# Graph layer with mean-aggregated edge messages, self transform, layer norm and residual

A Trainium2 kernel in raw Bass, and a series of changes to it. Each change is traced through the code, then its result is given.

The kernel normalizes 125-partition blocks of `x` into `h_f32`, splits them into fp16 high and low parts, and sums source rows per destination window by multiplying them with edge-count matrices in `slab`. Edges are taken in groups of `G = 120` steps, each cut into 24 units of five, with fewer units in the last group; VectorE builds one-hots, TensorE counts and multiplies, ScalarE copies counts out of PSUM, and GpSimd gathers edge chunks and scatters finished rows. A last phase runs `self_batches` for the self term, reloads the aggregate, and applies ReLU, layer norm, scale, offset and residual per block of `last_blocks`. Every engine runs its own instruction stream in one block, and only the named semaphores order them. Many buffers alternate by group parity, and their reuse is guarded by running counts such as `main_mm` and `sums_ready`.

## The inputs

The reference program's inputs, by name, type and shape:

~~~text
x: float32 [6250, 128]
src: int32 [200000]
dst: int32 [200000]
L0_gnn_W_msg: float32 [128, 128]
L0_gnn_W_self: float32 [128, 128]
L0_gnn_b_self: float32 [128]
L0_gnn_gamma: float32 [128]
L0_gnn_beta: float32 [128]
~~~

## The kernel

This version passes the check below. Parts that the changes do not touch are left out, as marked.

~~~python
import numpy as np
import concourse.bass as bass
import concourse.mybir as mybir
from concourse.alu_op_type import AluOpType as ALU
ACT = mybir.ActivationFunctionType
F32 = mybir.dt.float32
F16 = mybir.dt.float16
I32 = mybir.dt.int32
U32 = mybir.dt.uint32
EPS = 1e-5
MAGIC = float(3 << 22)
HSCALE = 4096.0
SKIP = float(1 << 18)
def build_layer(nc, x, src, dst, w_msg, w_self, b_self, gamma, beta, out):
    N, D = x.shape
    E = src.shape[0]
    NP = 125
    NT = N // NP
    EC = 125
    NCH = E // EC
    WIN = 2
    NWIN = -(-N // WIN)
    G = 120
    NG = -(-(NCH + NWIN - 1) // G)
    NCOL = G * WIN
    PCOL = 256
    PC = NP + NP % 2
    MC = NT * WIN
    US = 5
    UPG = G // US
    UPB = 4
    BS = UPB * US
    BPG = UPG // UPB
    RING = 3
    CB = 3
    CP = 100
    CI = NCH // CP
    BT = 10
    NB = NT // BT
    FREE_UNITS = 2
    LU = -(-(NCH + NWIN - 1 - (NG - 1) * G) // US)
    LG = LU * US
    SLOT_STEP = 64
    CH = CI // 2
    ROW = 2 * EC
    assert NP * NT == N and EC * NCH == E and CP * CI == NCH and NG % 2 == 0 and BT * NB == NT
    assert MC * US <= 512 and UPG % UPB == 0 and BPG % RING == 0 and NCOL <= PCOL and UPG % CB == 0 and 0 < LU < UPG and NT <= SLOT_STEP and CI % 2 == 0
    agg_rows = nc.dram_tensor("agg_rows", [N, D], F32, kind="Internal").ap()
    cont_rows = nc.dram_tensor("cont_rows", [NG, G], F32, kind="Internal").ap()
    chunk_rows = nc.dram_tensor("chunk_rows", [NCH, ROW], F32, kind="Internal").ap()
    def sb(name, shape, dt):
        return nc.alloc_sbuf_tensor(name, shape, dt)
    def ps(name, shape, dt=F32):
        return nc.alloc_psum_tensor(name, shape, dt)
    def sem(name):
        return nc.alloc_semaphore(name)
    last_blocks = [(t, BT) for t in range(0, NT - BT, BT)] + [(NT - BT, BT // 2), (NT - BT // 2, BT // 2)]
    LB = len(last_blocks)
    POOL_ADDS = (2, 4)
    DVE_OUT = (4, 5)
    x_f32 = sb("x_f32", [NP, NT, D], F32)
    h_f32 = sb("h_f32", [NP, NT, D], F32)
    h_hi = sb("h_hi", [NP, NT, D], F16)
    h_lo = sb("h_lo", [NP, NT, D], F16)
    slab = sb("slab", [128, 2, NT, PCOL], F16)
    agg_in = slab[0:NP].rearrange("p b t c -> p (b t c)").bitcast(F32)[:, 0:NT * D].rearrange("p (t d) -> p t d", d=D)
    oh_part = sb("oh_part", [EC, RING, BS, 128], F16)
    oh_cell = sb("oh_cell", [EC, RING, BS, MC], F16)
    same_win = sb("same_win", [128, NG * G], F32)
    def overlay(par, a, n):
        return slab[:, par].rearrange("p t c -> p (t c)")[:, a // 2:(a + n) // 2]
    OH_G = CI * 3 * NG * 2
# ... lines 73 to 156 left out
    p_rows = ps("p_rows", [128, 4, D])
    p_tabs = p_misc[0:EC, 0:192].bitcast(F16).rearrange("p (c k) -> p c k", c=3)[:, :, 0:G]
    p_deg = p_degs[0:WIN, 0:G]
    p_degr = p_degs[0:G, 384:384 + WIN]
    x_landed = [sem(f"x_landed{b}") for b in range(NB)]
    w_landed = sem("w_landed")
    before_landed = sem("before_landed")
    dst_landed = sem("dst_landed")
    src_landed = [sem("src_landed0"), sem("src_landed1")]
    parts_f = sem("parts_f")
    parts = sem("parts")
    src_scaled = sem("src_scaled")
    packed_dst = sem("packed_dst")
# ... lines 170 to 175 left out
    iotas = sem("iotas")
    dve = sem("dve")
    consts_ready = sem("consts_ready")
    var_ready = sem("var_ready")
    std_ready = sem("std_ready")
    shift_ready = sem("shift_ready")
    h_ready = sem("h_ready")
    hi_ready = sem("hi_ready")
    lo_ready = sem("lo_ready")
    w_turned = sem("w_turned")
    w_ready = sem("w_ready")
    h_turned = sem("h_turned")
    ht_ready = sem("ht_ready")
# ... lines 189 to 233 left out
    scaled = sem("scaled")
    out_ready = [sem(f"out_ready{b}") for b in range(len(last_blocks))]
    stored = sem("stored")
    chunk_src = src.rearrange("(p i e) -> p i e", i=CI, e=EC)
    rows_packed = chunk_rows.rearrange("(p i) w -> p i w", i=CI)
    x_nodes = x.rearrange("(p t) d -> p t d", t=NT)
    out_nodes = out.rearrange("(p t) d -> p t d", t=NT)
    agg_nodes = agg_rows.rearrange("(p t) d -> p t d", t=NT)
    chunk_dst = dst.rearrange("(p i e) -> p i e", i=CI, e=EC)
    self_batches = [(t, min(4, NT - t)) for t in range(0, NT, 4)]
    BATCHES = len(self_batches)
    SUMS_AT = 1
    ROWS_AT = 2
    def turned_h(n):
        return (p_misc[:, :], p_cnt[:, 0, :])[n % 2]
    with nc.Block() as block:
        @block.sync
        def _(sp):
            with nc.allow_non_contiguous_dma(reason="one destination per partition"):
                sp.dma_start(before_last[1:CP, :], chunk_dst[0:CP - 1, CI - 1:CI, EC - 1]).then_inc(before_landed, 16)
            sp.dma_start(dst_in, chunk_dst).then_inc(dst_landed, 16)
            for h in range(2):
                i = slice(h * CH, (h + 1) * CH)
                sp.dma_start(src_in[:, i, :], chunk_src[:, i, :]).then_inc(src_landed[h], 16)
            def load_x(b):
                sp.dma_start(x_f32[:, b * BT:(b + 1) * BT, :], x_nodes[:, b * BT:(b + 1) * BT, :]).then_inc(x_landed[b], 16)
            def store_chunks(h):
                i = slice(h * CH, (h + 1) * CH)
                sp.wait_ge(packed_dst, h + 1)
                sp.wait_ge(packed_parts, h + 1)
                sp.wait_ge(packed_tiles, h + 1)
                sp.dma_start(rows_packed[:, i, :], packed[:, i, :]).then_inc(chunks_stored, 16)
            load_x(0)
            load_x(1)
            store_chunks(0)
            store_chunks(1)
            load_x(2)
            sp.dma_start(w_in[:, 0, :], w_msg).then_inc(w_landed, 16)
            sp.dma_start(w_in[:, 1, :], w_self).then_inc(w_landed, 16)
            load_x(3)
            load_x(4)
            sp.dma_start(b_bc[:, :], b_self.rearrange("(a d) -> a d", a=1).to_broadcast([NP, D])).then_inc(w_landed, 16)
            sp.dma_start(gamma_bc[:, :], gamma.rearrange("(a d) -> a d", a=1).to_broadcast([NP, D])).then_inc(w_landed, 16)
            sp.dma_start(beta_bc[:, :], beta.rearrange("(a d) -> a d", a=1).to_broadcast([NP, D])).then_inc(w_landed, 16)
            sp.wait_ge(cont_turned, 1)
            sp.dma_start(cont_rows, cont_t[:, :]).then_inc(cont_stored, 16)
            sp.wait_ge(cont_stored, 16)
            sp.wait_ge(gathered[0], 16)
            sp.wait_ge(gathered[1], 16)
            sp.dma_start(same_win[:, :], cont_rows.rearrange("(a g) k -> a (g k)", a=1).to_broadcast([128, NG * G])).then_inc(same_landed, 16)
            sp.wait_ge(zero_ready, 1)
            sp.dma_start(agg_nodes, zero_row[:, :].unsqueeze(1).to_broadcast([NP, NT, D])).then_inc(zeroed, 16)
            sp.wait_ge(scattered[0], 16 * WIN * NG // 2)
            sp.wait_ge(scattered[1], 16 * WIN * NG // 2)
            for b, (t0, k) in enumerate(last_blocks):
                t = slice(t0, t0 + k)
                sp.dma_start(agg_in[:, t, :], agg_nodes[:, t, :]).then_inc(agg_landed[b], 16)
            for b, (t0, k) in enumerate(last_blocks):
                t = slice(t0, t0 + k)
                sp.wait_ge(out_ready[b], 1)
                sp.dma_start(out_nodes[:, t, :], agg_in[:, t, :]).then_inc(stored, 16)
            sp.wait_ge(stored, 16 * LB)
        @block.gpsimd
        def _(gp):
# ... lines 298 to 305 left out
            def await_count(sem, value):
                gp.wait_ge(sem, value)
                gp.sem_inc(pool_waits, 1)
            def gather(par, i):
                await_count(col_copied, i)
                gp.indirect_dma_start(out=edge_rows[:, par, :], out_offset=None, in_=chunk_rows,
                                      in_offset=bass.IndirectOffsetOnAxis(ap=chunk_col[:, par, :], axis=0),
                                      bounds_check=NCH - 1, oob_is_err=False).then_inc(gathered[par], 16)
            def copy_cols(par, col):
                gp.tensor_copy(chunk_col[:, par, :], chunk_of[:, col]).then_inc(col_copied, 1)
            NOPS = 3
            def make_codes(par, col, n_gathered, p0, n_turned):
                gp.tensor_copy(slot_col[:, par, :], slot_base[:, col]).then_inc(pool, 1)
                await_count(gathered[par], n_gathered)
                await_count(pool, p0 + 1)
                gp.tensor_scalar(slot_f[:, :], edge_rows[:, par, 0:EC], slot_col[:, par, :], WIN + 1.0, ALU.subtract, ALU.min).then_inc(pool, 1)
                if n_turned is not None:
                    await_count(tabs_mm, n_turned)
                await_count(pool, p0 + 2)
                gp.tensor_scalar(codes[:, 1, :], slot_f[:, :], 0.0, None, ALU.max).then_inc(pool, 1)
                await_count(pool, p0 + 3)
                gp.tensor_tensor(codes[:, 0, :], codes[:, 1, :], edge_halves[:, par, 3 * EC:4 * EC], ALU.add).then_inc(codes_ready, 1)
            def scatter(par, col, n_rows, n_copied, steps=G):
                if n_copied is not None:
                    await_count(scattered[par], n_copied)
                gp.tensor_copy(node_col[:, par, :], node_of[:, col, :]).then_inc(node_copied, 1)
                await_count(node_copied, n_rows)
                await_count(rows_ready, n_rows)
                for q in range(WIN):
                    gp.indirect_dma_start(out=agg_rows, out_offset=bass.IndirectOffsetOnAxis(ap=node_col[0:steps, par, q:q + 1], axis=0),
                                          in_=rows[0:steps, par, q, :], in_offset=None,
                                          bounds_check=N - 1, oob_is_err=False).then_inc(scattered[par], 16)
            def group(g, i, par, slots=True, fetch=True, code=True, store=True, first_store=False, steps=G):
                if slots:
                    await_count(tabs_ready, g + 1)
                    if not (isinstance(g, int) and g == 0):
                        await_count(deg_mm, g)
                    for r in range(WIN):
                        last = gp.tensor_scalar(slot_oh[:, r, :], tabs[:, par, 2, :, 0], r + 1.0, None, ALU.is_equal)
                    last.then_inc(slot_ready, 1)
                if fetch:
                    copy_cols(par, one(g + 2))
                    gather(par, g + 3)
                if code:
                    par1 = 1 - par
                    make_codes(par1, one(g + 1), 16 * (i + 1 + par), NOPS * (g + 1), g + 1)
                if store:
                    scatter(1 - par, g - 3, g - 2, None if first_store else 16 * WIN * (i - 2 + par), steps)
            def one(a):
                return bass.ds(a, 1)
# ... lines 356 to 358 left out
            gp.wait_ge(chunks_ready, 1)
            copy_cols(0, slice(0, 1))
            copy_cols(1, slice(1, 2))
            gp.wait_ge(chunks_stored, 32)
            gather(0, 1)
            gather(1, 2)
            gp.wait_ge(windows_ready, 1)
            make_codes(0, slice(0, 1), 16, 0, None)
            def high_part(b):
                t = slice(b * BT, (b + 1) * BT)
                gp.wait_ge(h_ready, BT * (b + 1))
                gp.tensor_copy(h_hi[:, t, :], h_f32[:, t, :]).then_inc(hi_ready, 1)
            def low_part(b):
                t = slice(b * BT, (b + 1) * BT)
                gp.wait_ge(hi_ready, b + 1)
                gp.tensor_tensor(h_lo[:, t, :], h_f32[:, t, :], h_hi[:, t, :], ALU.subtract).then_inc(lo_ready, 1)
            def add_beta(b):
                t = slice(b * BT, (b + 1) * BT)
                gp.wait_ge(h_ready, BT * (b + 1))
                gp.tensor_tensor(x_f32[:, t, :], x_f32[:, t, :], beta_bc[:, :].unsqueeze(1).to_broadcast([NP, BT, D]), ALU.add).then_inc(xb_ready, 1)
            group(0, 0, 0, store=False)
            low_part(0)
            low_part(1)
            low_part(2)
            gp.wait_ge(nodes_ready, 1)
            gp.wait_ge(zeroed, 16)
            gp.wait_ge(w_landed, 80)
            group(1, 0, 1, store=False)
            high_part(3)
            low_part(3)
            high_part(4)
            low_part(4)
            group(2, 1, 0, store=False)
            add_beta(0)
            add_beta(1)
            group(3, 1, 1, first_store=True)
            add_beta(2)
# ... lines 396 to 404 left out
            for g in range(NG, NG + 3):
                group(g, g // 2, g % 2, slots=False, fetch=False, code=False, steps=LG if g == NG + 2 else G)
            def add_self(b):
                t0, k = last_blocks[b]
                t = slice(t0, t0 + k)
                gp.wait_ge(agg_landed[b], 16)
                gp.wait_ge(self_ready, -(-(t0 + k) // 4))
                gp.tensor_tensor(agg_in[:, t, :], agg_in[:, t, :], h_f32[:, t, :], ALU.add).then_inc(o_ready[b], 1)
            def add_x(b):
                t0, k = last_blocks[b]
                t = slice(t0, t0 + k)
                gp.wait_ge(scaled, b + 1)
                gp.tensor_tensor(agg_in[:, t, :], agg_in[:, t, :], x_f32[:, t, :], ALU.add).then_inc(out_ready[b], 1)
            gp.wait_ge(xb_ready, NB)
            for b in POOL_ADDS:
# ... lines 420 to 424 left out
        def _(act):
            def turn_codes(g, par=0):
                act.wait_ge(tabs_mm, g + 1)
                if not isinstance(g, int) or g >= 2:
                    act.wait_ge(onehots_ready, BPG * (g - 1))
                    act.wait_ge(slot_ready, g - 1)
                act.activation(tabs[:, par, :, :, :], p_tabs.unsqueeze(3).to_broadcast([EC, 3, G, 2]), ACT.Copy).then_inc(tabs_ready, 1)
            def first_std(b):
                t = slice(b * BT, (b + 1) * BT)
                act.wait_ge(var_ready, b + 1)
                act.activation(std[:, t], mv[:, t, 1], ACT.Sqrt, scale=HSCALE ** -2).then_inc(std_ready, 1)
            def tile_ln(b, j0, n):
                act.wait_ge(shift_ready, b + 1)
                for j in range(b * BT + j0, b * BT + j0 + n):
                    act.activation(h_f32[:, j, :], x_f32[:, j, :], ACT.Relu, scale=rstd[:, j:j + 1], bias=shift[:, j:j + 1]).then_inc(h_ready, 1)
            def high_part(b):
                t = slice(b * BT, (b + 1) * BT)
                act.wait_ge(h_ready, BT * (b + 1))
                act.activation(h_hi[:, t, :], h_f32[:, t, :], ACT.Copy).then_inc(hi_ready, 1)
            def first_ln(b):
                first_std(b)
                tile_ln(b, 0, BT)
                high_part(b)
# ... lines 448 to 451 left out
            for h in range(2):
                i = slice(h * CH, (h + 1) * CH)
                act.wait_ge(src_landed[h], 16)
                act.activation(part_f[:, i, :], src_in[:, i, :], ACT.Copy, scale=1.0 / NT, bias=-(NT - 1) / 2.0 / NT).then_inc(parts_f, 1)
                act.wait_ge(parts_f, h + 1)
                act.activation(src_f[:, i, :], src_in[:, i, :], ACT.Copy, scale=1.0 / SLOT_STEP).then_inc(src_scaled, 1)
            for h in range(2):
                i = slice(h * CH, (h + 1) * CH)
                act.wait_ge(parts, h + 1)
                act.activation(packed_h[:, i, 0, :], part_r[:, i, :], ACT.Copy).then_inc(packed_parts, 1)
            first_ln(0)
            act.wait_ge(w_turned, 1)
            act.activation(wm_t[:, :], p_rows[:, 0, :], ACT.Copy, scale=1.0 / HSCALE).then_inc(w_ready, 1)
            act.activation(ws_t[:, :], p_rows[:, 1, :], ACT.Copy, scale=1.0 / HSCALE).then_inc(w_ready, 1)
            turn_codes(0)
            first_ln(1)
            first_ln(2)
            def filler(g, u):
                if g == 0 and u == 2:
                    first_std(3)
                if g == 0 and u == 5:
                    first_std(4)
                if g == 0 and 6 <= u < 6 + BT:
                    tile_ln(3, u - 6, 1)
                if g == 1 and u < BT:
                    tile_ln(4, u, 1)
            def group(g, par, counts=True, codes_next=True, has_rows=True, guard_rows=True, units=UPG, steps=G):
                rows_at = 19 if units == UPG else units - 1
                for u in range(units):
                    if counts:
                        act.wait_ge(counts_mm, UPG * g + u + 1)
                        if u == 0 and (not isinstance(g, int) or g >= 2):
                            act.wait_ge(main_mm, g - 1)
                        act.activation(slab[:, par, :, u * US * WIN:(u + 1) * US * WIN],
                                       p_cnt[:, u % CB, 0:US * MC].rearrange("p (t c) -> p t c", t=NT), ACT.Copy).then_inc(slab_written, 1)
                    if isinstance(g, int) and g < 2:
                        filler(g, u)
                    if u == 13 and codes_next:
                        turn_codes(g + 1, 1 - par)
                    if u == rows_at and has_rows:
                        act.wait_ge(rows_mm, g - 1)
                        act.wait_ge(deg_ready, g - 1)
                        if guard_rows:
                            act.wait_ge(scattered[par], 8 * WIN * (g - par) - 16 * WIN)
                        for q in range(WIN):
                            last = act.activation(rows[0:steps, par, q, :], p_rows[0:steps, q, :], ACT.Copy, scale=deg_inv[0:steps, g - 2, q:q + 1])
                        last.then_inc(rows_ready, 1)
            group(0, 0, has_rows=False)
            group(1, 1, has_rows=False)
            group(2, 0, guard_rows=False)
            group(3, 1, guard_rows=False)
            with act.Fori(2, NG // 2 - 1) as i:
                group(2 * i, 0)
                group(2 * i + 1, 1)
            group(NG - 2, 0)
            group(NG - 1, 1, codes_next=False, units=LU)
            for n, (t, k) in enumerate(self_batches):
                act.wait_ge(h_turned, n + 1)
                if n >= 2:
                    act.wait_ge(self_mm, n - 1)
                act.activation(h_t[:, n % 2, 0:k, :], turned_h(n).rearrange("p (t e) -> p t e", t=4)[:, 0:k, 0:NP], ACT.Copy).then_inc(ht_ready, 1)
                if n == 0:
                    group(NG, 0, counts=False, codes_next=False)
                if n == ROWS_AT:
                    group(NG + 1, 1, counts=False, codes_next=False, steps=LG)
            def relu(b):
                t0, k = last_blocks[b]
                t = slice(t0, t0 + k)
                act.wait_ge(o_ready[b], 1)
                act.activation(agg_in[:, t, :], agg_in[:, t, :], ACT.Relu).then_inc(o_relu, 1)
            relu(0)
            for b, (t0, k) in enumerate(last_blocks):
                t = slice(t0, t0 + k)
                act.wait_ge(var_ready, NB + b + 1)
                act.activation(std[:, t], mv[:, t, 1], ACT.Sqrt).then_inc(std_ready, 1)
                if b + 1 < LB:
                    relu(b + 1)
                act.wait_ge(shift_ready, NB + b + 1)
                for j in range(t0, t0 + k):
                    last = act.activation(agg_in[:, j, :], agg_in[:, j, :], ACT.Identity, scale=rstd[:, j:j + 1], bias=shift[:, j:j + 1])
                last.then_inc(normed, 1)
        @block.vector
        def _(v):
            done = [0]
            def own(ins):
                done[0] += 1
                ins.then_inc(dve, 1)
                v.wait_ge(dve, done[0])
            def bn_of(tiles, t0, k=BT):
                for j in range(k):
                    last = v.bn_stats(stats[:, j, :], tiles[:, t0 + j, :])
                own(last)
            def aggr_of(t0, k=BT):
                for j in range(k):
                    last = v.bn_aggr(mv[:, t0 + j, :], stats[:, j, :])
                own(last)
                v.tensor_scalar(mv[:, t0:t0 + k, 1], mv[:, t0:t0 + k, 1], EPS, None, ALU.add).then_inc(var_ready, 1)
            def stats_of(tiles, t0, k=BT):
                bn_of(tiles, t0, k)
                aggr_of(t0, k)
            def first_stats(b):
                v.wait_ge(x_landed[b], 16)
                stats_of(x_f32, b * BT)
            def shifts_of(n, t0, k=BT):
                t = slice(t0, t0 + k)
                v.wait_ge(std_ready, n + 1)
                own(v.reciprocal(rstd[:, t], std[:, t]))
                v.scalar_tensor_tensor(out=shift[:, t], in0=mv[:, t, 0], scalar=-1.0, in1=rstd[:, t], op0=ALU.mult, op1=ALU.mult).then_inc(shift_ready, 1)
            v.wait_ge(iotas, 6)
            v.tensor_copy(iota_k[:, :], iota_g[:, :])
# ... lines 562 to 580 left out
            own(v.scalar_tensor_tensor(out=n_steps[:, :], in0=wins[:, 1, :], scalar=1.0, in1=wins[:, 0, :], op0=ALU.add, op1=ALU.subtract))
            v.tensor_tensor_scan(steps_inc[:, :], ones[0:CP, 0:CI], n_steps[:, :], 0.0, ALU.mult, ALU.add).then_inc(inc_ready, 1)
            own(v.scalar_tensor_tensor(out=jump[:, :], in0=wins[:, 0, :], scalar=-1.0, in1=wins[:, 2, :], op0=ALU.add, op1=ALU.subtract))
            own(v.tensor_scalar(jump_f[:, :], jump[:, :], 1.0 / 64, MAGIC, ALU.mult, ALU.add))
# ... lines 585 to 593 left out
            def round_parts(h):
                i = slice(h * CH, (h + 1) * CH)
                v.wait_ge(parts_f, h + 1)
                v.tensor_scalar(part_r[:, i, :], part_f[:, i, :], MAGIC, MAGIC, ALU.add, ALU.subtract).then_inc(parts, 1)
            def pack_tiles(h):
                i = slice(h * CH, (h + 1) * CH)
                v.wait_ge(src_scaled, h + 1)
                v.wait_ge(parts, h + 1)
                v.scalar_tensor_tensor(out=packed_h[:, i, 1, :], in0=part_r[:, i, :], scalar=-float(NT) / SLOT_STEP, in1=src_f[:, i, :],
                                       op0=ALU.mult, op1=ALU.add).then_inc(packed_tiles, 1)
            round_parts(0)
            v.tensor_tensor(oh_k[:, :, :].rearrange("p i (c e) -> p i c e", e=2),
                            iota_k[:, :].rearrange("p (c e) -> p c e", e=2).unsqueeze(1).to_broadcast([CP, CI, G // 2, 2]),
                            start_k2[:, :, :].unsqueeze(2).to_broadcast([CP, CI, G // 2, 2]), ALU.is_equal)
            own(v.tensor_tensor(oh_g[:, :, 0, :], iota_g[:, 0:NG].unsqueeze(1).to_broadcast([CP, CI, NG]),
                                start_g[:, :].unsqueeze(2).to_broadcast([CP, CI, NG]), ALU.is_equal))
            v.tensor_tensor(oh_g[:, :, 1, :], oh_g[:, :, 0, :], jump_hi[:, :].unsqueeze(2).to_broadcast([CP, CI, NG]), ALU.mult)
            v.tensor_tensor(oh_g[:, :, 2, :], oh_g[:, :, 0, :], jump_lo[:, :].unsqueeze(2).to_broadcast([CP, CI, NG]), ALU.mult).then_inc(oh_steps, 1)
            pack_tiles(0)
            round_parts(1)
            v.wait_ge(marks_mm, 1)
            v.tensor_copy(marks[:, 0, :], p_misc[0:G, 0:NG])
            own(v.tensor_copy(marks_lo[:, :], p_misc[0:G, 2 * NG:3 * NG]))
            v.scalar_tensor_tensor(out=marks[:, 1, :], in0=p_misc[0:G, NG:2 * NG], scalar=64.0, in1=marks_lo[:, :],
                                   op0=ALU.mult, op1=ALU.add).then_inc(marks_ready, 1)
            pack_tiles(1)
            v.wait_ge(marks_ready, 1)
            v.tensor_scalar(cont[:, :], marks[:, 1, :], -1.0, None, ALU.is_equal).then_inc(cont_ready, 1)
            v.wait_ge(cont_ready, 1)
            v.wait_ge(consts_ready, 1)
            v.tensor_scalar(cont_skip[:, 0:NG], cont[:, :], SKIP, None, ALU.mult)
            v.wait_ge(prefix_mm, 1)
            totals = p_rows[0:G, 0, 0:2 * NG].rearrange("p (h g) -> p h g", h=2)
            within = p_rows[0:G, 1, 0:2 * NG].rearrange("p (h g) -> p h g", h=2)
            v.tensor_tensor_scan(tot_scan[:, 0, :], ones[0:G, 0:NG], totals[:, 0, :], 0.0, ALU.mult, ALU.add)
            own(v.tensor_tensor_scan(tot_scan[:, 1, :], ones[0:G, 0:NG], totals[:, 1, :], 0.0, ALU.mult, ALU.add))
            own(v.tensor_tensor(tot_ex[:, :, :], tot_scan[:, :, :], totals, ALU.subtract))
            own(v.tensor_tensor(prefix[:, :, :], tot_ex[:, :, :], within, ALU.add))
            v.tensor_scalar(chunk_of[:, :], prefix[:, 0, :], -1.0, None, ALU.add).then_inc(chunks_ready, 1)
            own(v.tensor_tensor(window[:, :], prefix[:, 1, :], step_no[:, :], ALU.add))
            v.tensor_scalar(slot_base[:, :], window[:, :], float(WIN), -1.0, ALU.mult, ALU.add).then_inc(windows_ready, 1)
            v.wait_ge(cont_mm, 1)
            v.tensor_copy(cont_t[:, :], p_degs[0:NG, 0:G]).then_inc(cont_turned, 1)
            v.wait_ge(nodes_mm, 1)
            own(v.scalar_tensor_tensor(out=node_base[:, :], in0=window[:, :], scalar=float(WIN), in1=p_misc[0:G, 0:NG], op0=ALU.mult, op1=ALU.add))
            for r in range(WIN):
                last = v.tensor_scalar(node_of[:, :, r], node_base[:, :], float(r), None, ALU.add)
            last.then_inc(nodes_ready, 1)
            first_stats(0)
            v.wait_ge(x_landed[1], 16)
            bn_of(x_f32, BT)
            shifts_of(0, 0 * BT)
            aggr_of(BT)
            first_stats(2)
            shifts_of(1, 1 * BT)
            def filler(n):
                if n == 0:
                    first_stats(3)
                    shifts_of(2, 2 * BT)
                if n == 1:
                    first_stats(4)
                    shifts_of(3, 3 * BT)
                if n == 4:
                    shifts_of(4, 4 * BT)
            def group(g, par, build=True, join=True, first_join=False, units=UPG, width=G):
                if build:
                    v.wait_ge(tabs_ready, g + 1)
                scan_at, max_at, inv_at, join_at = (12, 16, 20, 16) if units == UPG else (4, units - 1, units - 1, 5)
                for u in range(units):
                    if build and u % UPB == 0:
                        n = u // UPB
                        r = n % RING
                        if not (isinstance(g, int) and g == 0 and n < RING):
                            v.wait_ge(counts_mm, UPG * g + u + UPB * (1 - RING))
                        bs = min(BS, (units - u) * US)
                        k = slice(u * US, u * US + bs)
                        v.tensor_tensor(oh_part[:, r, 0:bs, 0:PC].rearrange("p s (c e) -> p s c e", e=2),
                                        iota_part[:, 0:PC].rearrange("p (c e) -> p c e", e=2).unsqueeze(1).to_broadcast([EC, bs, PC // 2, 2]),
                                        tabs[:, par, 0, k, :].unsqueeze(2).to_broadcast([EC, bs, PC // 2, 2]), ALU.is_equal)
                        v.tensor_tensor(oh_cell[:, r, 0:bs, :].rearrange("p s (c e) -> p s c e", e=2),
                                        iota_cell[:, :].rearrange("p (c e) -> p c e", e=2).unsqueeze(1).to_broadcast([EC, bs, MC // 2, 2]),
                                        tabs[:, par, 1, k, :].unsqueeze(2).to_broadcast([EC, bs, MC // 2, 2]), ALU.is_equal).then_inc(onehots_ready, 1)
                    if isinstance(g, int) and g == 0 and u % UPB == 0:
                        filler(u // UPB)
                    if build and u == scan_at:
                        v.wait_ge(deg_mm, g + 1)
                        first = isinstance(g, int) and g == 0
                        if first:
                            v.wait_ge(same_landed, 16)
                        if not first:
                            v.wait_ge(deg_scanned, g)
                        if not (isinstance(g, int) and g <= 1):
                            v.wait_ge(degr_mm, g - 1)
                        v.tensor_tensor_scan(deg_scan[:, par, :], same_win[0:WIN, at(g)], p_deg,
                                             0.0 if first else deg_scan[:, 1 - par, G - 1:G], ALU.mult, ALU.add).then_inc(deg_scanned, 1)
                    if u == join_at and join:
                        v.wait_ge(main_mm, g - 1)
                        if not first_join:
                            v.wait_ge(sums_ready, g - 2)
                            if not (isinstance(g, int) and g == 3):
                                v.wait_ge(rows_mm, g - 3)
                        for r4 in range(WIN):
                            c = slice(r4, width * WIN, WIN)
                            last = v.tensor_tensor_scan(sums[:, par, c], same_win[:, bass.ds((g - 2) * G, width)], p_main[:, par, c],
                                                        0.0 if first_join else sums[:, 1 - par, NCOL - WIN + r4:NCOL - WIN + r4 + 1],
                                                        ALU.mult, ALU.add)
                        last.then_inc(sums_ready, 1)
                    if build and u == max_at:
                        v.wait_ge(degr_mm, g + 1)
                        if not (isinstance(g, int) and g == 0):
                            v.wait_ge(deg_ready, g)
                        v.tensor_scalar(deg_max[:, :], p_degr, 1.0, None, ALU.max).then_inc(deg_max_done, 1)
                    if build and u == inv_at:
                        v.wait_ge(deg_max_done, g + 1)
                        v.reciprocal(deg_inv[:, g, :], deg_max[:, :]).then_inc(deg_ready, 1)
            def at(g):
                return bass.ds(g * G, G)
# ... lines 711 to 718 left out
            group(NG - 1, 1, units=LU)
            group(NG, 0, build=False)
            def add_bias(n):
                t, k = self_batches[n]
                v.wait_ge(self_mm, n + 1)
                v.tensor_tensor(h_f32[:, t:t + k, :], p_cnt[0:NP, 1 + n % 2, 0:k * D].rearrange("p (t d) -> p t d", d=D),
                                b_bc[:, :].unsqueeze(1).to_broadcast([NP, k, D]), ALU.add).then_inc(self_ready, 1)
            v.wait_ge(w_landed, 80)
            for n in range(BATCHES):
                if n == SUMS_AT:
                    group(NG + 1, 1, build=False, width=LG)
                add_bias(n)
            def add_self(b):
                t0, k = last_blocks[b]
                t = slice(t0, t0 + k)
                v.wait_ge(agg_landed[b], 16)
                v.wait_ge(self_ready, -(-(t0 + k) // 4))
                v.tensor_tensor(agg_in[:, t, :], agg_in[:, t, :], h_f32[:, t, :], ALU.add).then_inc(o_ready[b], 1)
            def finish(b):
                t0, k = last_blocks[b]
                t = slice(t0, t0 + k)
                v.wait_ge(normed, b + 1)
                v.tensor_tensor(agg_in[:, t, :], agg_in[:, t, :], gamma_bc[:, :].unsqueeze(1).to_broadcast([NP, k, D]), ALU.mult).then_inc(scaled, 1)
                if b in DVE_OUT:
                    v.wait_ge(xb_ready, NB)
                    v.wait_ge(scaled, b + 1)
                    v.tensor_tensor(agg_in[:, t, :], agg_in[:, t, :], x_f32[:, t, :], ALU.add).then_inc(out_ready[b], 1)
            for b in range(2):
                if b not in POOL_ADDS:
                    add_self(b)
            for b, (t0, k) in enumerate(last_blocks):
                v.wait_ge(o_relu, b + 1)
                stats_of(agg_in, t0, k)
                if b >= 2:
                    finish(b - 2)
                shifts_of(NB + b, t0, k)
                if b + 2 < LB and b + 2 not in POOL_ADDS:
                    add_self(b + 2)
            finish(LB - 2)
            finish(LB - 1)
        @block.tensor
        def _(pe):
# ... lines 761 to 771 left out
            pe.matmul(p_rows[0:G, 1, 0:2 * NG], tri_le[:, :], flat, start=True, stop=True).then_inc(prefix_mm, 1)
            pe.wait_ge(windows_ready, 1)
            pe.matmul(p_misc[0:G, 0:NG], next_step[:, :], cont_skip[:, 0:NG], start=True, stop=False)
            pe.matmul(p_misc[0:G, 0:NG], next_group[:, :], cont_skip[:, 1:NG + 1], start=False, stop=True).then_inc(nodes_mm, 1)
            pe.wait_ge(cont_ready, 1)
            pe.transpose(p_degs[0:NG, 0:G], cont[:, :], ident[0:G, 0:G]).then_inc(cont_mm, 1)
            pe.wait_ge(w_landed, 80)
            pe.wait_ge(windows_ready, 1)
            pe.transpose(p_rows[:, 0, :], w_in[:, 0, :], ident[:, :])
            pe.transpose(p_rows[:, 1, :], w_in[:, 1, :], ident[:, :]).then_inc(w_turned, 1)
            def turn(g, par=0):
                pe.wait_ge(codes_ready, g + 1)
                if not (isinstance(g, int) and g == 0):
                    pe.wait_ge(tabs_ready, g)
                pe.transpose(p_tabs[:, 0, :], edge_halves[:, par, 2 * EC:3 * EC], ident16[:, :])
                for c in range(2):
                    mm = pe.transpose(p_tabs[:, 1 + c, :], codes[:, c, :], ident16[:, :])
                mm.then_inc(tabs_mm, 1)
            pe.wait_ge(nodes_ready, 1)
            turn(0)
            def counts(g, par, u):
                if u % UPB == 0:
                    pe.wait_ge(onehots_ready, BPG * g + u // UPB + 1)
                if not (isinstance(g, int) and g == 0 and u < CB):
                    pe.wait_ge(slab_written, UPG * g + u + 1 - CB)
                for s in range(US):
                    k = u % UPB * US + s
                    o = p_cnt[:, u % CB, 0:US * MC].rearrange("p (t s r) -> p t s r", s=US, r=WIN)[:, :, s, :]
                    mm = pe.matmul(o, oh_part[:, u // UPB % RING, k, :], oh_cell[:, u // UPB % RING, k, :].rearrange("p (t r) -> p t r", r=WIN),
                                   start=(s == 0), stop=(s == US - 1), skip_group_check=True)
                mm.then_inc(counts_mm, 1)
            def products(par, a0, a1, first, cols=NCOL):
                for m in range(a0, a1):
                    a, part = m // 2, m % 2
                    if first and m % (2 * BT) == 0:
                        pe.wait_ge(lo_ready, a // BT + 1)
                    mm = pe.matmul(p_main[:, par, 0:cols], (h_hi, h_lo)[part][:, a, :], slab[0:NP, par, a, 0:cols],
                                   start=(m == 0), stop=(m == 2 * NT - 1))
                return mm
            def group(g, par, build=True, prod=True, free=True, has_rows=True, codes_next=True, wait_rows=True, units=UPG):
                nb = units - FREE_UNITS
                deg_at, degr_at, rows_at = (4, 13, 18) if units == UPG else (2, units - 2, units - 1)
                for u in range(units):
                    if build:
                        counts(g, par, u)
                    if prod and u >= FREE_UNITS:
                        if u == FREE_UNITS:
                            pe.wait_ge(slab_written, UPG * g)
                            if free:
                                pe.wait_ge(sums_ready, g - 2)
                        j = u - FREE_UNITS
                        mm = products(1 - par, 2 * NT * j // nb, 2 * NT * (j + 1) // nb, isinstance(g, int) and g == 1)
                        if u == units - 1:
                            mm.then_inc(main_mm, 1)
                    if u == 12 and codes_next:
                        turn(g + 1, 1 - par)
                    if u == deg_at and build:
                        pe.wait_ge(slot_ready, g + 1)
                        if not (isinstance(g, int) and g == 0):
                            pe.wait_ge(deg_max_done, g)
                        for r in range(WIN):
                            mm = pe.matmul(p_deg, slot_sel[:, r, :], slot_oh[:, r, :], start=(r == 0), stop=(r == WIN - 1))
                        mm.then_inc(deg_mm, 1)
                    if u == degr_at and build:
                        pe.wait_ge(deg_scanned, g + 1)
                        mm = pe.matmul(p_degr, deg_scan[:, par, :], ident[0:WIN, 0:WIN], start=True, stop=True)
                        mm.then_inc(degr_mm, 1)
                    if u == rows_at and has_rows:
                        rows_of(g, par, wait_rows)
            def rows_of(g, par, wait_rows=True, steps=G):
                pe.wait_ge(sums_ready, g - 1)
                if wait_rows:
                    pe.wait_ge(rows_ready, g - 2)
                for q in range(WIN):
                    mm = pe.matmul(p_rows[0:steps, q, :], sums[:, par, q:steps * WIN:WIN], wm_t[:, :], start=True, stop=True)
                mm.then_inc(rows_mm, 1)
            pe.wait_ge(pads_ready, 1)
            group(0, 0, prod=False, has_rows=False)
            group(1, 1, free=False, has_rows=False)
            group(2, 0, free=False, wait_rows=False)
            group(3, 1)
            with pe.Fori(2, NG // 2 - 1) as i:
# ... lines 854 to 858 left out
            def turn_h(n):
                t, k = self_batches[n]
                if n >= 2:
                    pe.wait_ge(ht_ready, n - 1)
                for j in range(k):
                    mm = pe.transpose(turned_h(n)[:, j * 128:j * 128 + NP], h_f32[:, t + j, :], ident[0:NP, 0:NP])
                mm.then_inc(h_turned, 1)
# ... lines 866 to 869 left out
            rows_of(NG, 0)
            products(1, NT, 2 * NT, False, LG * WIN).then_inc(main_mm, 1)
            for n, (t, k) in enumerate(self_batches):
                if n == ROWS_AT:
# ... lines 874 to 883 left out
_INS = ["x", "src", "dst", "L0_gnn_W_msg", "L0_gnn_W_self", "L0_gnn_b_self", "L0_gnn_gamma", "L0_gnn_beta"]
def kernel(**inputs):
# ... lines 886 to 889 left out
    for name in _INS:
        a = np.ascontiguousarray(inputs[name])
        arrays[f"in_{name}"] = a
        args.append(nc.dram_tensor(f"in_{name}", a.shape, mybir.dt.from_np(a.dtype), kind="ExternalInput").ap())
    out = nc.dram_tensor("out", inputs["x"].shape, F32, kind="ExternalOutput").ap()
# ... lines 895 to 898 left out
~~~

## The check

Each version is built for the chip and then run in the instruction-level simulator with its race detector on. The run must end, and the outputs must be finite and agree with the reference within bounds. A version can fail by a data race (a PSUM bank conflict among them), a semaphore race, a deadlock, NaN or inf, wrong values, a read of memory that it has not written, or a refusal by the build. The simulator fills memory that was never written with NaN and refuses most reads of bytes that still belong to an earlier tile.

## Change 1, to the kernel above

~~~diff
--- before.py
+++ after.py
@@ -640,19 +640,18 @@
                 last = v.tensor_scalar(node_of[:, :, r], node_base[:, :], float(r), None, ALU.add)
             last.then_inc(nodes_ready, 1)
             first_stats(0)
-            v.wait_ge(x_landed[1], 16)
-            bn_of(x_f32, BT)
-            shifts_of(0, 0 * BT)
-            aggr_of(BT)
-            first_stats(2)
-            shifts_of(1, 1 * BT)
+            shifts_of(0, 0)
+            first_stats(1)
             def filler(n):
                 if n == 0:
+                    shifts_of(1, BT)
+                    first_stats(2)
+                if n == 1:
+                    shifts_of(2, 2 * BT)
                     first_stats(3)
-                    shifts_of(2, 2 * BT)
-                if n == 1:
+                if n == 2:
+                    shifts_of(3, 3 * BT)
                     first_stats(4)
-                    shifts_of(3, 3 * BT)
                 if n == 4:
                     shifts_of(4, 4 * BT)
             def group(g, par, build=True, join=True, first_join=False, units=UPG, width=G):
~~~

The change has VectorE run `shifts_of(0, 0)` before `first_stats(1)`, and moves `shifts_of(1, BT)` and the statistics and shifts of later blocks into `filler` calls in its group 0. Two things are to be checked: whether ScalarE's `first_ln(1)` and `first_ln(2)`, issued before its own group 0, wait on no `shift_ready` count that depends on that group, and whether `stats` is read by `aggr_of` before `bn_of` refills it.

`turn_codes(0)` stands before `first_ln(1)` on ScalarE, so `tabs_ready` reaches 1 and VectorE enters its group 0. The one-hots at `u` 0, 4 and 8 wait for no `counts_mm`, since `n < RING` with `RING = 3`. `filler(0)` needs `std_ready` 2 from `first_std(1)`, whose `var_ready` 2 comes from `first_stats(1)`; it then gives `shift_ready` 2 and `var_ready` 3. `first_std(2)` answers with `std_ready` 3, and `filler(1)` gives `shift_ready` 3. Both ScalarE calls therefore finish without ScalarE's group 0. Only `filler(2)` and `filler(4)` need that group: `first_std(3)` at unit 2 wants `counts_mm` 3, which the first one-hots allow, and `first_std(4)` at unit 5 wants 6, which the second allow.

`bn_of` writes `stats[:, j, :]` for ten tiles, and `aggr_of` reads them with ten `bn_aggr`. Each list ends in `own(last)`, which holds VectorE until its last instruction has incremented `dve`; the Trainium skill (PSUM — Partial Sum Buffer) calls that queue strict FIFO. Every `first_stats` now runs the pair back to back, so no refill stands between a fill and its reads. `mv` is sliced by block, so `shifts_of` reads no slice being rewritten.

Verdict: it passes the check.

Result: the version passed the check.

## Change 2, on top of change 1

~~~diff
--- before.py
+++ after.py
@@ -160,6 +160,7 @@
     p_degr = p_degs[0:G, 384:384 + WIN]
     x_landed = [sem(f"x_landed{b}") for b in range(NB)]
     w_landed = sem("w_landed")
+    vec_landed = sem("vec_landed")
     before_landed = sem("before_landed")
     dst_landed = sem("dst_landed")
     src_landed = [sem("src_landed0"), sem("src_landed1")]
@@ -243,6 +244,7 @@
     self_batches = [(t, min(4, NT - t)) for t in range(0, NT, 4)]
     BATCHES = len(self_batches)
     SUMS_AT = 1
+    FIRST_ADD_AT = 9
     ROWS_AT = 2
     def turned_h(n):
         return (p_misc[:, :], p_cnt[:, 0, :])[n % 2]
@@ -270,17 +272,17 @@
             load_x(2)
             sp.dma_start(w_in[:, 0, :], w_msg).then_inc(w_landed, 16)
             sp.dma_start(w_in[:, 1, :], w_self).then_inc(w_landed, 16)
+            sp.wait_ge(cont_turned, 1)
+            sp.dma_start(cont_rows, cont_t[:, :]).then_inc(cont_stored, 16)
+            sp.wait_ge(gathered[0], 16)
+            sp.wait_ge(gathered[1], 16)
             load_x(3)
             load_x(4)
-            sp.dma_start(b_bc[:, :], b_self.rearrange("(a d) -> a d", a=1).to_broadcast([NP, D])).then_inc(w_landed, 16)
-            sp.dma_start(gamma_bc[:, :], gamma.rearrange("(a d) -> a d", a=1).to_broadcast([NP, D])).then_inc(w_landed, 16)
-            sp.dma_start(beta_bc[:, :], beta.rearrange("(a d) -> a d", a=1).to_broadcast([NP, D])).then_inc(w_landed, 16)
-            sp.wait_ge(cont_turned, 1)
-            sp.dma_start(cont_rows, cont_t[:, :]).then_inc(cont_stored, 16)
             sp.wait_ge(cont_stored, 16)
-            sp.wait_ge(gathered[0], 16)
-            sp.wait_ge(gathered[1], 16)
             sp.dma_start(same_win[:, :], cont_rows.rearrange("(a g) k -> a (g k)", a=1).to_broadcast([128, NG * G])).then_inc(same_landed, 16)
+            sp.dma_start(b_bc[:, :], b_self.rearrange("(a d) -> a d", a=1).to_broadcast([NP, D])).then_inc(vec_landed, 16)
+            sp.dma_start(gamma_bc[:, :], gamma.rearrange("(a d) -> a d", a=1).to_broadcast([NP, D])).then_inc(vec_landed, 16)
+            sp.dma_start(beta_bc[:, :], beta.rearrange("(a d) -> a d", a=1).to_broadcast([NP, D])).then_inc(vec_landed, 16)
             sp.wait_ge(zero_ready, 1)
             sp.dma_start(agg_nodes, zero_row[:, :].unsqueeze(1).to_broadcast([NP, NT, D])).then_inc(zeroed, 16)
             sp.wait_ge(scattered[0], 16 * WIN * NG // 2)
@@ -382,7 +384,7 @@
             low_part(2)
             gp.wait_ge(nodes_ready, 1)
             gp.wait_ge(zeroed, 16)
-            gp.wait_ge(w_landed, 80)
+            gp.wait_ge(vec_landed, 48)
             group(1, 0, 1, store=False)
             high_part(3)
             low_part(3)
@@ -611,12 +613,12 @@
             v.tensor_tensor(oh_g[:, :, 2, :], oh_g[:, :, 0, :], jump_lo[:, :].unsqueeze(2).to_broadcast([CP, CI, NG]), ALU.mult).then_inc(oh_steps, 1)
             pack_tiles(0)
             round_parts(1)
+            pack_tiles(1)
             v.wait_ge(marks_mm, 1)
             v.tensor_copy(marks[:, 0, :], p_misc[0:G, 0:NG])
             own(v.tensor_copy(marks_lo[:, :], p_misc[0:G, 2 * NG:3 * NG]))
             v.scalar_tensor_tensor(out=marks[:, 1, :], in0=p_misc[0:G, NG:2 * NG], scalar=64.0, in1=marks_lo[:, :],
                                    op0=ALU.mult, op1=ALU.add).then_inc(marks_ready, 1)
-            pack_tiles(1)
             v.wait_ge(marks_ready, 1)
             v.tensor_scalar(cont[:, :], marks[:, 1, :], -1.0, None, ALU.is_equal).then_inc(cont_ready, 1)
             v.wait_ge(cont_ready, 1)
@@ -722,17 +724,19 @@
                 v.wait_ge(self_mm, n + 1)
                 v.tensor_tensor(h_f32[:, t:t + k, :], p_cnt[0:NP, 1 + n % 2, 0:k * D].rearrange("p (t d) -> p t d", d=D),
                                 b_bc[:, :].unsqueeze(1).to_broadcast([NP, k, D]), ALU.add).then_inc(self_ready, 1)
-            v.wait_ge(w_landed, 80)
-            for n in range(BATCHES):
-                if n == SUMS_AT:
-                    group(NG + 1, 1, build=False, width=LG)
-                add_bias(n)
             def add_self(b):
                 t0, k = last_blocks[b]
                 t = slice(t0, t0 + k)
                 v.wait_ge(agg_landed[b], 16)
                 v.wait_ge(self_ready, -(-(t0 + k) // 4))
                 v.tensor_tensor(agg_in[:, t, :], agg_in[:, t, :], h_f32[:, t, :], ALU.add).then_inc(o_ready[b], 1)
+            v.wait_ge(vec_landed, 48)
+            for n in range(BATCHES):
+                if n == SUMS_AT:
+                    group(NG + 1, 1, build=False, width=LG)
+                add_bias(n)
+                if n == FIRST_ADD_AT:
+                    add_self(0)
             def finish(b):
                 t0, k = last_blocks[b]
                 t = slice(t0, t0 + k)
@@ -742,9 +746,7 @@
                     v.wait_ge(xb_ready, NB)
                     v.wait_ge(scaled, b + 1)
                     v.tensor_tensor(agg_in[:, t, :], agg_in[:, t, :], x_f32[:, t, :], ALU.add).then_inc(out_ready[b], 1)
-            for b in range(2):
-                if b not in POOL_ADDS:
-                    add_self(b)
+            add_self(1)
             for b, (t0, k) in enumerate(last_blocks):
                 v.wait_ge(o_relu, b + 1)
                 stats_of(agg_in, t0, k)
@@ -774,7 +776,7 @@
             pe.matmul(p_misc[0:G, 0:NG], next_group[:, :], cont_skip[:, 1:NG + 1], start=False, stop=True).then_inc(nodes_mm, 1)
             pe.wait_ge(cont_ready, 1)
             pe.transpose(p_degs[0:NG, 0:G], cont[:, :], ident[0:G, 0:G]).then_inc(cont_mm, 1)
-            pe.wait_ge(w_landed, 80)
+            pe.wait_ge(w_landed, 32)
             pe.wait_ge(windows_ready, 1)
             pe.transpose(p_rows[:, 0, :], w_in[:, 0, :], ident[:, :])
             pe.transpose(p_rows[:, 1, :], w_in[:, 1, :], ident[:, :]).then_inc(w_turned, 1)
~~~

The change reorders the sync queue's loads, counts the three vector loads on a new `vec_landed`, and moves `pack_tiles(1)` and `add_self(0)` earlier on VectorE. Two things are to be checked: whether `agg_landed[0]` can arrive without any batch after `FIRST_ADD_AT`, and whether each reader of `w_in`, `b_bc`, `gamma_bc` and `beta_bc` waits for the full count on the semaphore that now covers it.

`agg_landed[0]` follows the two `scattered` waits on the sync queue, and GpSimd's last scatter, in group `NG + 2`, awaits `rows_ready` `NG`. ScalarE adds one per group from 2 to `NG + 1`, the last at batch `ROWS_AT = 2`. The sums behind it are VectorE's join at `SUMS_AT = 1`. `add_self(0)` stands behind `add_bias(9)` and wants `self_ready` 3, long since given. VectorE has thus issued its share of the chain before it stops, and no batch after 9 is needed.

Two loads add 32 to `w_landed`, and TensorE waits for 32 before transposing `w_in`. Three loads add 48 to `vec_landed`; VectorE waits for 48 ahead of `b_bc` and `gamma_bc`, GpSimd ahead of `beta_bc`. The Trainium skill (DMA: Bandwidth & Descriptors) says only a transfer's full 16 means landed, and each wait asks for the whole sum.

The vector loads now follow `cont_turned` and both `gathered` waits. VectorE copies `cont_t` before `first_stats(0)`, and GpSimd issues both gathers before its `vec_landed` wait, so nothing closes into a circle. The earlier `pack_tiles(1)` waits for `parts` 2 from the call just above it and for `src_scaled` 2, which ScalarE gives after `src_landed[1]` and its own `parts_f`.

Verdict: it passes the check.

Result: the version passed the check.

## Change 3, on top of change 2

~~~diff
--- before.py
+++ after.py
@@ -56,6 +56,7 @@
         return nc.alloc_semaphore(name)
     last_blocks = [(t, BT) for t in range(0, NT - BT, BT)] + [(NT - BT, BT // 2), (NT - BT // 2, BT // 2)]
     LB = len(last_blocks)
+    FIRST_POOL_LN = 3
     POOL_ADDS = (2, 4)
     DVE_OUT = (4, 5)
     x_f32 = sb("x_f32", [NP, NT, D], F32)
@@ -180,6 +181,8 @@
     var_ready = sem("var_ready")
     std_ready = sem("std_ready")
     shift_ready = sem("shift_ready")
+    scaled_x = sem("scaled_x")
+    shifted_x = sem("shifted_x")
     h_ready = sem("h_ready")
     hi_ready = sem("hi_ready")
     lo_ready = sem("lo_ready")
@@ -366,10 +369,12 @@
             gather(1, 2)
             gp.wait_ge(windows_ready, 1)
             make_codes(0, slice(0, 1), 16, 0, None)
-            def high_part(b):
+            def normalize(b):
                 t = slice(b * BT, (b + 1) * BT)
-                gp.wait_ge(h_ready, BT * (b + 1))
-                gp.tensor_copy(h_hi[:, t, :], h_f32[:, t, :]).then_inc(hi_ready, 1)
+                gp.wait_ge(shift_ready, b + 1)
+                gp.tensor_tensor(h_f32[:, t, :], x_f32[:, t, :], rstd[:, t].unsqueeze(2).to_broadcast([NP, BT, D]), ALU.mult).then_inc(scaled_x, 1)
+                gp.wait_ge(scaled_x, b - FIRST_POOL_LN + 1)
+                gp.tensor_tensor(h_f32[:, t, :], h_f32[:, t, :], shift[:, t].unsqueeze(2).to_broadcast([NP, BT, D]), ALU.add).then_inc(shifted_x, 1)
             def low_part(b):
                 t = slice(b * BT, (b + 1) * BT)
                 gp.wait_ge(hi_ready, b + 1)
@@ -382,13 +387,12 @@
             low_part(0)
             low_part(1)
             low_part(2)
+            normalize(3)
             gp.wait_ge(nodes_ready, 1)
             gp.wait_ge(zeroed, 16)
             gp.wait_ge(vec_landed, 48)
             group(1, 0, 1, store=False)
-            high_part(3)
             low_part(3)
-            high_part(4)
             low_part(4)
             group(2, 1, 0, store=False)
             add_beta(0)
@@ -461,22 +465,36 @@
                 i = slice(h * CH, (h + 1) * CH)
                 act.wait_ge(parts, h + 1)
                 act.activation(packed_h[:, i, 0, :], part_r[:, i, :], ACT.Copy).then_inc(packed_parts, 1)
-            first_ln(0)
+            def relu_x(b):
+                t = slice(b * BT, (b + 1) * BT)
+                act.wait_ge(shifted_x, b - FIRST_POOL_LN + 1)
+                act.activation(h_f32[:, t, :], h_f32[:, t, :], ACT.Relu).then_inc(h_ready, BT)
+            first_std(0)
+            tile_ln(0, 0, BT // 2)
+            turn_codes(0)
+            tile_ln(0, BT // 2, BT - BT // 2)
+            high_part(0)
             act.wait_ge(w_turned, 1)
             act.activation(wm_t[:, :], p_rows[:, 0, :], ACT.Copy, scale=1.0 / HSCALE).then_inc(w_ready, 1)
             act.activation(ws_t[:, :], p_rows[:, 1, :], ACT.Copy, scale=1.0 / HSCALE).then_inc(w_ready, 1)
-            turn_codes(0)
             first_ln(1)
-            first_ln(2)
             def filler(g, u):
-                if g == 0 and u == 2:
+                if g == 0 and u == 1:
+                    first_std(2)
+                if g == 0 and 4 <= u < 9:
+                    tile_ln(2, 2 * (u - 4), 2)
+                if g == 0 and u == 5:
                     first_std(3)
-                if g == 0 and u == 5:
+                if g == 0 and u == 9:
+                    high_part(2)
                     first_std(4)
-                if g == 0 and 6 <= u < 6 + BT:
-                    tile_ln(3, u - 6, 1)
+                if g == 0 and u == 20:
+                    relu_x(3)
+                    high_part(3)
                 if g == 1 and u < BT:
                     tile_ln(4, u, 1)
+                if g == 1 and u == BT:
+                    high_part(4)
             def group(g, par, counts=True, codes_next=True, has_rows=True, guard_rows=True, units=UPG, steps=G):
                 rows_at = 19 if units == UPG else units - 1
                 for u in range(units):
@@ -507,6 +525,11 @@
                 group(2 * i + 1, 1)
             group(NG - 2, 0)
             group(NG - 1, 1, codes_next=False, units=LU)
+            def relu(b):
+                t0, k = last_blocks[b]
+                t = slice(t0, t0 + k)
+                act.wait_ge(o_ready[b], 1)
+                act.activation(agg_in[:, t, :], agg_in[:, t, :], ACT.Relu).then_inc(o_relu, 1)
             for n, (t, k) in enumerate(self_batches):
                 act.wait_ge(h_turned, n + 1)
                 if n >= 2:
@@ -516,12 +539,8 @@
                     group(NG, 0, counts=False, codes_next=False)
                 if n == ROWS_AT:
                     group(NG + 1, 1, counts=False, codes_next=False, steps=LG)
-            def relu(b):
-                t0, k = last_blocks[b]
-                t = slice(t0, t0 + k)
-                act.wait_ge(o_ready[b], 1)
-                act.activation(agg_in[:, t, :], agg_in[:, t, :], ACT.Relu).then_inc(o_relu, 1)
-            relu(0)
+                if n == BATCHES - 1:
+                    relu(0)
             for b, (t0, k) in enumerate(last_blocks):
                 t = slice(t0, t0 + k)
                 act.wait_ge(var_ready, NB + b + 1)
~~~

The change gives block 3's normalization to GpSimd with `relu_x` on ScalarE, moves `high_part` and other layer-norm steps among ScalarE's fillers, and calls `relu(0)` inside the batch loop. Two things are to be checked: whether the waits joining `normalize(3)`, `relu_x(3)` and VectorE's `filler` form no cycle, and whether every `h_ready` count waited on, including the step of `BT`, means that block of `h_f32` is complete.

`normalize(3)` waits for `shift_ready` 4, which `filler(2)` gives at VectorE unit 8 after `std_ready` 4. ScalarE gives that in `first_std(3)` at unit 5, once `filler(1)` has raised `var_ready` to 4. Ahead of `normalize(3)`, GpSimd's `low_part(2)` needs `hi_ready` 3, from `high_part(2)` at ScalarE unit 9. `relu_x(3)` waits only at unit 20. TensorE's unit 12 needs `codes_ready` 2 and its unit 4 needs `slot_ready` 1, both issued in GpSimd's group 0, ahead of the `low_part` calls. The chain runs from unit 5 to 9 to 20 and never back.

`tile_ln` adds 10 to `h_ready` for each of blocks 0 and 1, and 10 for block 2 over units 4 to 8. `relu_x(3)` adds `BT` in one step, giving 40, and `tile_ln(4, u, 1)` brings 50 in group 1. All these increments are ScalarE's, in block order, and every wait shown is a multiple of 10.

Inside `normalize`, `scaled_x` 1 separates multiply from add, and `shifted_x` 1 precedes the ReLU, so 40 means block 3 is complete. `relu(0)` still follows the last batch.

Verdict: it passes the check.

Result: the version passed the check.

## Change 4, on top of change 2

~~~diff
--- before.py
+++ after.py
@@ -467,14 +467,17 @@
             act.activation(ws_t[:, :], p_rows[:, 1, :], ACT.Copy, scale=1.0 / HSCALE).then_inc(w_ready, 1)
             turn_codes(0)
             first_ln(1)
-            first_ln(2)
+            first_std(2)
             def filler(g, u):
-                if g == 0 and u == 2:
+                if g == 0 and u == 3:
+                    tile_ln(2, 0, BT)
+                    high_part(2)
+                if g == 0 and u == 4:
                     first_std(3)
-                if g == 0 and u == 5:
+                if g == 0 and u == 8:
                     first_std(4)
-                if g == 0 and 6 <= u < 6 + BT:
-                    tile_ln(3, u - 6, 1)
+                if g == 0 and 9 <= u < 9 + BT:
+                    tile_ln(3, u - 9, 1)
                 if g == 1 and u < BT:
                     tile_ln(4, u, 1)
             def group(g, par, counts=True, codes_next=True, has_rows=True, guard_rows=True, units=UPG, steps=G):
@@ -507,6 +510,11 @@
                 group(2 * i + 1, 1)
             group(NG - 2, 0)
             group(NG - 1, 1, codes_next=False, units=LU)
+            def relu(b):
+                t0, k = last_blocks[b]
+                t = slice(t0, t0 + k)
+                act.wait_ge(o_ready[b], 1)
+                act.activation(agg_in[:, t, :], agg_in[:, t, :], ACT.Relu).then_inc(o_relu, 1)
             for n, (t, k) in enumerate(self_batches):
                 act.wait_ge(h_turned, n + 1)
                 if n >= 2:
@@ -516,12 +524,8 @@
                     group(NG, 0, counts=False, codes_next=False)
                 if n == ROWS_AT:
                     group(NG + 1, 1, counts=False, codes_next=False, steps=LG)
-            def relu(b):
-                t0, k = last_blocks[b]
-                t = slice(t0, t0 + k)
-                act.wait_ge(o_ready[b], 1)
-                act.activation(agg_in[:, t, :], agg_in[:, t, :], ACT.Relu).then_inc(o_relu, 1)
-            relu(0)
+                if n == FIRST_ADD_AT + 1:
+                    relu(0)
             for b, (t0, k) in enumerate(last_blocks):
                 t = slice(t0, t0 + k)
                 act.wait_ge(var_ready, NB + b + 1)
@@ -642,18 +646,19 @@
                 last = v.tensor_scalar(node_of[:, :, r], node_base[:, :], float(r), None, ALU.add)
             last.then_inc(nodes_ready, 1)
             first_stats(0)
-            shifts_of(0, 0)
-            first_stats(1)
+            v.wait_ge(x_landed[1], 16)
+            bn_of(x_f32, BT)
+            shifts_of(0, 0 * BT)
+            aggr_of(BT)
+            first_stats(2)
+            shifts_of(1, 1 * BT)
             def filler(n):
                 if n == 0:
-                    shifts_of(1, BT)
-                    first_stats(2)
+                    first_stats(3)
+                    shifts_of(2, 2 * BT)
                 if n == 1:
-                    shifts_of(2, 2 * BT)
-                    first_stats(3)
-                if n == 2:
+                    first_stats(4)
                     shifts_of(3, 3 * BT)
-                    first_stats(4)
                 if n == 4:
                     shifts_of(4, 4 * BT)
             def group(g, par, build=True, join=True, first_join=False, units=UPG, width=G):
~~~

The change restores VectorE's earlier statistics order, moves block 2's `tile_ln` and `high_part` into ScalarE's `filler`, and calls `relu(0)` inside the batch loop. Two things are to be checked: whether `o_ready[0]` can be reached without any ScalarE work placed after `relu(0)` at `FIRST_ADD_AT + 1`, and whether each `var_ready`, `std_ready` and `shift_ready` wait is met by work already issued on the other engine.

`o_ready[0]` comes from `add_self(0)`, behind `add_bias(9)` on VectorE, which needs `self_mm` 10. ScalarE writes `h_t` for batch 9 one iteration before `relu(0)`, and batch 10's `h_t` stands ahead of `relu(0)` in the same iteration. With 13 batches, the largest wait in `turn_h` is `ht_ready` 11, which batch 10 meets. `agg_landed[0]` needs `rows_ready` `NG`, whose last increment is at `ROWS_AT = 2`. Nothing that feeds `o_ready[0]` lies after `relu(0)`.

Before group 0, VectorE raises `var_ready` to 3 and `shift_ready` to 2; `first_std(1)` supplies the `std_ready` 2 that `shifts_of(1, 1 * BT)` wants, after `turn_codes(0)`, which no VectorE group feeds. `first_std(2)` then gives 3, so `filler(0)` reaches `var_ready` 4 and `shift_ready` 3.

ScalarE's unit 3 takes `shift_ready` 3. `filler(1)` stands after the second one-hots, so `counts_mm` 5 can arrive, and unit 4's `first_std(3)` gives `std_ready` 4 back. Unit 8 finds `var_ready` 5, unit 9 `shift_ready` 4, and `filler(4)` finds `std_ready` 5. Each of these waits is met by work that does not stand behind it.

Verdict: it passes the check.

Result: the version passed the check.

## Change 5, on top of change 1

~~~diff
--- before.py
+++ after.py
@@ -616,7 +616,6 @@
             own(v.tensor_copy(marks_lo[:, :], p_misc[0:G, 2 * NG:3 * NG]))
             v.scalar_tensor_tensor(out=marks[:, 1, :], in0=p_misc[0:G, NG:2 * NG], scalar=64.0, in1=marks_lo[:, :],
                                    op0=ALU.mult, op1=ALU.add).then_inc(marks_ready, 1)
-            pack_tiles(1)
             v.wait_ge(marks_ready, 1)
             v.tensor_scalar(cont[:, :], marks[:, 1, :], -1.0, None, ALU.is_equal).then_inc(cont_ready, 1)
             v.wait_ge(cont_ready, 1)
~~~

The change removes the call `pack_tiles(1)` from the VectorE block and leaves `pack_tiles(0)` and everything else as it was. Two things are to be checked: whether `packed_tiles` still reaches each count that `store_chunks` waits for, and whether `packed_h[:, i, 1, :]` is written for both halves before `packed` is stored to `chunk_rows`.

`pack_tiles` carries the increment `then_inc(packed_tiles, 1)`, and the version it starts from calls it for both halves. With one call left, the count stops at 1. On the sync queue `store_chunks(0)` asks for 1 and passes; `store_chunks(1)` runs `sp.wait_ge(packed_tiles, h + 1)` with `h = 1`, asks for 2 and stays there.

Behind that wait stand `load_x(2)` and both `w_in` loads, so `w_landed` stays 0 and TensorE stops at `pe.wait_ge(w_landed, 80)`. Without its transposes, `w_turned` stays 0, and ScalarE stops after `first_ln(0)`, ahead of `turn_codes(0)`. VectorE gets through `first_stats(1)` on the two blocks already loaded, then waits in group 0 for `tabs_ready` 1. GpSimd holds at `packed_tiles` 2 with 1 given. VectorE is past the place where the second half was packed, so no engine can raise `packed_tiles`.

The second half of `packed_h[:, i, 1, :]` also loses the write that `pack_tiles(1)` made. That fault would show in the store to `chunk_rows`, but the wait stands ahead of the transfer, so the deadlock is met first.

Verdict: it deadlocks.

Result: the version deadlocked.

~~~text
DeadlockException: Deadlock detected!
simulate(): machine quiescent with 29 timeline(s) still parked — deadlock:
  core 0 I-114: parked on SemWait { wait: SyncWait { sync_type: semaphore, id: 115, ant_name: Some("packed_tiles"), wait_mode: sem_ge_imm, wait_value: Some(2), wait_reg: None }, receive_overhead_ns: 8 }
  core 0 I-1568: parked on SemWait { wait: SyncWait { sync_type: semaphore, id: 157, ant_name: Some("tabs_ready"), wait_mode: sem_ge_imm, wait_value: Some(1), wait_reg: None }, receive_overhead_ns: 7 }
  core 0 I-1569: parked on DeviceAcquire { device: Engine { engine: DVE, component: WAIT_STAGE }, role: OTHER, parts: DeviceParts { mask: 65535, mode: 0 } }
  core 0 I-1571: parked on DeviceAcquire { device: Engine { engine: DVE, component: WAIT_STAGE }, role: OTHER, parts: DeviceParts { mask: 65535, mode: 0 } }
[cut]
~~~
